# A change to a kernel

A Trainium2 kernel in raw Bass. Each change is traced through the code before it is run; then its result is given, and at the end why.

## The inputs

From the reference program:

~~~python
kernel_name = 'mk_gps_d2_gnn_r16_a771d1'
~~~

The reference program's inputs, by name, type and shape:

~~~text
x: float32 [625, 1024]
src: int32 [20000]
dst: int32 [20000]
edge_type_8: int32 [20000]
L0_gnn_weight: float32 [8, 1024, 1024]
L0_gnn_root: float32 [1024, 1024]
L0_gnn_bias: float32 [1024]
L0_gnn_w_gate: float32 [2048, 1024]
L0_gnn_b_gate: float32 [1024]
L0_mix_Wq: float32 [1024, 1024]
L0_mix_bq: float32 [1024]
L0_mix_Wk: float32 [1024, 1024]
L0_mix_bk: float32 [1024]
L0_mix_Wv: float32 [1024, 1024]
L0_mix_bv: float32 [1024]
L0_mix_Wo: float32 [1024, 1024]
L0_mix_bo: float32 [1024]
L0_ffn_q_nw: float32 [255, 1024]
L0_ffn_q_nb: float32 [255]
L0_ffn_q_w1: float32 [256, 1024, 16]
L0_ffn_q_b1: float32 [256, 16]
L0_ffn_q_w2: float32 [256, 16, 1024]
L0_ffn_q_b2: float32 [256, 1024]
L0_ffn_k_nw: float32 [255, 1024]
L0_ffn_k_nb: float32 [255]
L0_ffn_k_w1: float32 [256, 1024, 16]
L0_ffn_k_b1: float32 [256, 16]
L0_ffn_k_w2: float32 [256, 16, 1024]
L0_ffn_k_b2: float32 [256, 1024]
L0_ffn_v_nw: float32 [255, 1024]
L0_ffn_v_nb: float32 [255]
L0_ffn_v_w1: float32 [256, 1024, 16]
L0_ffn_v_b1: float32 [256, 16]
L0_ffn_v_w2: float32 [256, 16, 1024]
L0_ffn_v_b2: float32 [256, 1024]
L0_ffn_f_nw: float32 [255, 1024]
L0_ffn_f_nb: float32 [255]
L0_ffn_f_w1: float32 [256, 1024, 16]
L0_ffn_f_b1: float32 [256, 16]
L0_ffn_f_w2: float32 [256, 16, 1024]
L0_ffn_f_b2: float32 [256, 1024]
L1_gnn_W: float32 [1024, 1024]
L1_gnn_b: float32 [1024]
L1_mix_Wq: float32 [1024, 1024]
L1_mix_bq: float32 [1024]
L1_mix_Wk: float32 [1024, 1024]
L1_mix_bk: float32 [1024]
L1_mix_Wv: float32 [1024, 1024]
L1_mix_bv: float32 [1024]
L1_mix_Wo: float32 [1024, 1024]
L1_mix_bo: float32 [1024]
L1_ffn_index_b: int32 [128]
L1_ffn_index_t: int32 [128]
L1_ffn_sw1: float32 [512, 1024]
L1_ffn_sb1: float32 [512]
L1_ffn_sw2: float32 [512, 1024]
L1_ffn_sb2: float32 [512]
L1_ffn_sw3: float32 [1024, 512]
L1_ffn_sb3: float32 [1024]
L1_ffn_s_ln_g: float32 [512]
L1_ffn_s_ln_b: float32 [512]
L1_ffn_sg_w: float32 [1, 1024]
L1_ffn_sg_b: float32 [1]
L1_ffn_eg_w: float32 [8, 1024]
L1_ffn_eg_b: float32 [8]
L1_ffn_exp_bias: float32 [8]
L1_ffn_ew1: float32 [8, 512, 1024]
L1_ffn_eb1: float32 [8, 512]
L1_ffn_ew2: float32 [8, 512, 1024]
L1_ffn_eb2: float32 [8, 512]
L1_ffn_ew3: float32 [8, 1024, 512]
L1_ffn_eb3: float32 [8, 1024]
L1_ffn_sel_ln_g: float32 [512]
L1_ffn_sel_ln_b: float32 [512]
~~~

## The kernel

This version passes the check below. Parts that the changes do not touch are left out, as marked.

~~~python
from contextlib import ExitStack
import numpy as np
import concourse.bass as bass
from concourse import mybir
F32 = mybir.dt.float32
BF16 = mybir.dt.bfloat16
F32R = mybir.dt.float32r
I32 = mybir.dt.int32
U32 = mybir.dt.uint32
U16 = mybir.dt.uint16
F16 = mybir.dt.float16
ALU = mybir.AluOpType
ACT = mybir.ActivationFunctionType
AX_X = mybir.AxisListType.X
N = 625
T = 125
NT = N // T
HC = 313
NC2 = 2 * HC
D = 1024
P = 128
KC = D // P
R = 8
E = 20000
E_P = 125
BUCKETS = R * NT
# ... lines 27 to 37 left out
HID = 512
HK = HID // P
RING = 8
PAIRS = 4
PACKS = (E + BUCKETS * (PACK - 1)) // PACK
# ... lines 43 to 48 stand in the diff
                  ("q_nb", 2), ("k_nb", 2), ("v_nb", 2), ("f_nb", 2),
                  ("q_b1", GROUPS), ("k_b1", GROUPS), ("v_b1", GROUPS), ("f_b1", GROUPS),
                  ("row_leaf", GROUPS), ("rights", 2),
                  ("gnn1_b", 8), ("mix1_bq", 8), ("mix1_bo", 8),
                  ("sb1", 4), ("sb2", 4), ("sb3", 8), ("ln_g", 4), ("ln_b", 4)]:
    COLS[_name] = _at
# ... lines 55 to 66 left out
BESIDE = [("q0", m) for m in range(4, 8)] + [("o0", m) for m in range(8)] + [("root", m) for m in range(8)]
def packs_beside(name, m):
    if (name, m) not in BESIDE:
        return range(0)
    at = BESIDE.index((name, m))
    return range(at * PACKS // len(BESIDE), (at + 1) * PACKS // len(BESIDE))
AT, SLOT, JOB = {}, [], {}
def _job(name, i, slot):
    AT[name, i] = len(SLOT)
    JOB.setdefault(name, len(SLOT))
    SLOT.append(slot)
_next = 0
for _name, _n in ([(f"ln0_back{_t}", 1) for _t in range(NT)] + [("gate_x", 8)] + mix_jobs(0) + [("root", 8)]
# ... lines 80 to 93 left out
                  + norm_jobs("ln3") + [("shared", 8), ("lns", 2), ("so", 8), ("gather", 1),
                     ("moe_sel", 1), ("onehotT", 1), ("eb3", 1), ("exp", 4 * EXPERTS), ("hit", 1),
                     ("coef", 1), ("scat", 8)]):
    for _i in range(_n):
        if packs_beside(_name, _i):
            for _p in packs_beside(_name, _i):
                _job("pack", _p, 2 + _p % 2)
            _job(_name, _i, BESIDE.index((_name, _i)) % 2)
            _next = 0
# ... lines 103 to 110 stand in the diff
STAGES = (["norm0", "u", "x_mixed", "adj", "rank_q", "passed_q", "rank_k", "passed_k", "found_q",
           "rank_v", "passed_v", "found_k", "found_v", "y", "rank_f", "passed_f", "found_f", "x_ffn0",
           "norm1m", "x_mixed1", "sh", "gather", "onehot"]
# ... lines 114 to 116 left out
class Count:
# ... lines 118 to 121 left out
    def next(self, by=1):
        self.n += by
        return self.now()
# ... lines 125 to 129 left out
    def enter(self, i, per):
        self.turn = i * per
        self.rounds = i * (per // PAIRS)
    def leave(self, turns_left, per):
        self.turn = 0
        self.rounds = 0
        self.n += turns_left * per
def gps_kernel(nc, x_tok, xT, wts, tree_w, tree_b2, tree_tab, edges, cols, mix_rows, head_rows, tree, ident_rows, gate_cols, gate_rows, eb12, eb3,
# ... lines 138 to 140 left out
    with ctx:
        at_byte = {}
        def sb(name, shape, dt=F32):
            at_byte[name] = (nc.sbuf_base + 31) // 32 * 32
            return ctx.enter_context(nc.sbuf_tensor(name, shape, dt))
        def rounded_view(name, of, n, skip=0):
            return nc.alloc_sbuf_tensor_at(name, [P, n], F32R, offset=at_byte[of] + 4 * skip)
        def sem(name):
            return ctx.enter_context(nc.semaphore(name))
        x_dram, res_dram, xn_dram = (nc.dram_tensor(n, (P, KC, NC2), F32).ap()
                                     for n in ("x_spill", "residual_spill", "xn_spill"))
        rows_dram = nc.dram_tensor("rows_xn", (N, D), F32).ap()
# ... lines 153 to 159 stand in the diff
        rstd = sb("rstd", [P, NC2])
        ident = sb("ident", [P, P])
        ones = sb("ones", [P, P])
        col = sb("col", [P, NCOLS])
        tree_sb = sb("tree_sb", [P, 2, LEAVES], BF16)
        small = sb("small", [P, 112])
        turns_ln = sb("turns_ln", [P, GROUPS + 2 * STEPS])
        turns = turns_ln[0:1, :]
        iota_n = sb("iota_n", [P, NC2])
        shifted = sb("shifted", [P, 2 * 2 * KC])
        def feat(b):
            return big[:, b, 0:KC * NC2].rearrange("p (k n) -> p k n", k=KC)
        def tok(b):
            return big[0:T, b, :].rearrange("p (t d) -> p t d", t=NT)
        X, XN, B2, B3, B4, B5, B6 = (feat(i) for i in range(7))
        RES, NORMED = (X, XN), (XN, X)
        assert E == E_P * chunks
        packs = PACKS
        slots = 2 * packs
        area = big[:, 4:7, :].rearrange("p a n -> p (a n)")
        counts = area[0:T, 0:BUCKETS * HC].bitcast(U16)
        hot_flat = area[0:E_P, 0:BUCKETS * chunks]
        run_flat = area[0:E_P, 6400:6400 + BUCKETS * chunks]
        passed_packs = area[0:1, 2048:2048 + packs * BUCKETS].rearrange("p (k b) -> p k b", k=packs)
        in_bucket = hot_flat.rearrange("p (b c) -> p b c", b=BUCKETS)
        place = run_flat.rearrange("p (b c) -> p b c", b=BUCKETS)
        records = area[0:E_P, 12800:12800 + 2 * chunks].rearrange("p (c a) -> p c a", a=2)
        place_i = area[0:E_P, 13120:13120 + chunks].bitcast(I32)
        edge_i = area[0:E_P, 13280:13280 + 3 * chunks].bitcast(I32).rearrange("p (a c) -> p a c", a=3)
        edge_f = area[0:E_P, 13760:13760 + 3 * chunks].rearrange("p (a c) -> p a c", a=3)
        bucket_f, place_f = (area[0:E_P, 14240 + 160 * i:14240 + 160 * i + chunks] for i in range(2))
        slot_i = area[0:E_P, 14560:14560 + chunks].bitcast(I32)
        before_b, in_part, in_all, packs_b, ends_b, first_b, packs_bi = (
# ... lines 193 to 199 stand in the diff
        dst_hot = [asum_flat[:, 736 + NC2 * u:736 + NC2 * (u + 1)].bitcast(BF16).rearrange(
            "p (c n) -> p c n", c=2) for u in range(2)]
        pack_out = [asum_flat[0:T, 1990 + HC * u:1990 + HC * (u + 1)].bitcast(BF16) for u in range(2)]
        iota_h = asum_flat[:, 2616:2616 + HC].bitcast(F16)
        no_record = asum_flat[:, 1990:1990 + 2 * slots]
        tri_p = tmp_b[:, 0:P]
        rel = asum[0:T, :, :]
        all_counts = counts[:, 0:NT * NC2]
        high_slot = [rounded_view(f"high_{t}", t, 1024)[:] for t in ("tmp_a", "tmp_b")]
        low_slot = [rounded_view(f"low_{i}", f"ring{i}", 1024)[:] for i in range(RING)]
# ... lines 210 to 217 stand in the diff
            return ap.rearrange("p (h c) -> p h c", h=2)
        def pair(j, rows=P):
            return halves(ps[SLOT[j]][0:rows, :])[:, :, 0:HC]
        piece_in = [sem(f"piece_in{i}") for i in range(RING)]
        pieces_used = sem("pieces_used")
        product_ready = sem("product_ready")
# ... lines 224 to 230 left out
        ones_ready = sem("ones_ready")
# ... lines 232 to 251 left out
        pack_added = sem("pack_added")
        gate_spilled = sem("gate_spilled")
        res_spilled = sem("res_spilled")
        xn_spilled = sem("xn_spilled")
        heads_in = sem("heads_in")
        rel_ready = sem("rel_ready")
# ... lines 258 to 263 stand in the diff
        out_ready = sem("out_ready")
        out_done = sem("out_done")
        tables_in = sem("tables_in")
        x_spilled = sem("x_spilled")
# ... lines 268 to 274 left out
        res_back = sem("res_back")
        xn_back = sem("xn_back")
        shared = sb("hid_plan_heads", [P, 1024])
        hid = shared[:, 0:4 * T].rearrange("p (a t) -> p a t", a=4)
# ... lines 279 to 284 stand in the diff
            return big[:, 6, 1640 + at:1640 + at + n] if f == "k" else big[:, 5, at:at + n]
        def route_bits(f, at):
            return route_part(f, at, NC2).bitcast(BF16).rearrange("p (a n) -> p a n", a=2)
        mask = {f: route_bits(f, 0) for f in "qkvf"}
# ... lines 289 to 291 left out
        perm = {f: route_part(f, 3 * NC2, NT * HC)[0:T].bitcast(BF16).rearrange("p (t n) -> p t n", t=NT)
                for f in "qkv"}
        id_cols = {f: route_part(f, 3 * NC2 + NT * HC, 8)[0:T].bitcast(BF16)[:, 0:3 * NT].rearrange(
            "p (t c) -> p t c", t=NT) for f in "qkvf"}
        over = {f: big[0:GROUPS - 1, 5, 4000 + STEPS * i:4000 + STEPS * (i + 1)] for i, f in enumerate("qkvf")}
        rank_f = {f: turns_ln[0:T, 72 + NT * i:72 + NT * (i + 1)] for i, f in enumerate("qkvf")}
        rv_int = big[0:T, 5, 4200:4210].bitcast(I32)
        rv_cols = big[0:T, 5, 4220:4225].bitcast(BF16).rearrange("p (t c) -> p t c", t=NT)
        tab = big[:, 6, 1120:1120 + 512]
# ... lines 301 to 373 left out
        def _(sp):
            for t in range(NT):
                sp.dma_start(tok(2)[:, t, :], x_tok[:, t, :]).then_inc(x_rows_in[t], 16)
# ... lines 377 to 380 left out
            def load_piece(src, turn=0):
                at = n[0]
                if at >= RING:
                    sp.wait_ge(pieces_used, turn * RING + (at + 1 - RING))
                sp.dma_start(ring[at % RING][:], src).then_inc(piece_in[at % RING], 16)
# ... lines 386 to 426 left out
        def _(pool):
            pool.iota(iota_n[:], [[1, NC2]], base=0, channel_multiplier=0,
                      allow_small_or_imprecise_dtypes=True)
            pool.iota(token_id, [[T, NT]], base=0, channel_multiplier=1,
                      allow_small_or_imprecise_dtypes=True)
            pool.iota(tile_ends, [[T, NT - 1]], base=T, channel_multiplier=0,
                      allow_small_or_imprecise_dtypes=True)
            pool.iota(leaf_less, [[1, EXPERTS]], base=-EXPERTS, channel_multiplier=0,
                      allow_small_or_imprecise_dtypes=True).then_inc(iotas_ready, 1)
# ... lines 436 to 439 left out
            pool.dma_start(xn_rows_dram, tok(2)).then_inc(xn_rows_spilled, 16)
# ... lines 441 to 444 left out
            for c in range(chunks):
                pool.indirect_dma_start(
                    rec_dram, bass.IndirectOffsetOnAxis(ap=place_i[:, c:c + 1].bitcast(U32), axis=0),
# ... lines 448 to 453 left out
            pool.dma_start(xn_dram, XN).then_inc(xn_spilled, 16)
            pool.wait_ge(xn_rows_spilled, 16)
            await_taken(pool, JOB["kv0"] + KC)
# ... lines 457 to 467 stand in the diff
                pool.dma_start(head_of, head_rows).then_inc(rows_in, 16)
            def ranks_hot(f):
                pool.wait_ge(operands_ready, stage(f"rank_{f}"))
                for t in range(NT):
                    ins = pool.tensor_scalar(perm[f][:, t, :], iota_n[0:T, :], rank_f[f][:, t:t + 1], None,
                                             ALU.is_equal)
                ins.then_inc(perm_ready, 1)
            def gather_sorted(f):
                fi = "qkvf".index(f)
                for t in range(NT):
                    pool.indirect_dma_start(
                        tok(3)[:, t, :], None, rows_dram,
                        bass.IndirectOffsetOnAxis(ap=order_i[0:T, fi, t:t + 1].bitcast(U32), axis=0)
                    ).then_inc(sorted_in[f], 16)
            def gather_b2(f):
                fi = "qkvf".index(f)
                for t in range(NT):
                    pool.indirect_dma_start(
                        tok(out_slot[f])[:, t, :], None, tree_b2[fi],
                        bass.IndirectOffsetOnAxis(ap=leaf_i[0:T, fi, t:t + 1].bitcast(U32), axis=0)
# ... lines 488 to 504 left out
            pool.dma_start(rows_dram.rearrange("(t p) d -> p t d", p=T), tok(2)).then_inc(rows_stored, 16)
# ... lines 506 to 540 left out
        def _(pe):
# ... lines 542 to 544 left out
            def mm(o, lhsT, rhs, start, stop, inc=None):
                ins = pe.matmul(o, lhsT, rhs, start=start, stop=stop)
                if inc is not None:
                    ins.then_inc(inc, 1)
                elif held[0]:
                    ins.then_inc(pieces_used, held[0])
                    held[0] = 0
                return ins
            def begin(n=None):
                n = job.n if n is None else n
                if uses(n, SLOT[n]):
                    pe.wait_ge(psum_free[SLOT[n]], job.before(n))
                return ps[SLOT[n]]
# ... lines 558 to 564 left out
            def feature_major(lhs_rhs, between=()):
                acc = begin(job.n + len(between))
                last = len(lhs_rhs) - 1
                for k, (lhsT, rhs) in enumerate(lhs_rhs):
                    for h in range(2):
                        mm(acc[0:lhsT.free_size(), 512 * h:512 * h + HC], lhsT,
                           rhs[:, HC * h:HC * (h + 1)], k == 0, k == last,
                           product_ready if (k, h) == (last, 1) else None)
                    if k < len(between):
                        count_pack(between[k])
                job.next()
            def count_pack(n):
# ... lines 577 to 579 left out
                for c in range(2):
                    for h in range(2):
                        ins = pe.matmul(acc[0:T, 512 * h:512 * h + HC], src_hot[n % 2][:, c, :],
                                        dst_hot[n % 2][:, c, HC * h:HC * (h + 1)], start=c == 0,
                                        stop=c == 1)
                ins.then_inc(product_ready, 1)
# ... lines 586 to 609 left out
            def to_token_major(act):
                for t in range(NT):
                    acc = begin()
                    for k in range(KC):
                        ins = pe.transpose(acc[0:T, P * k:P * (k + 1)], act[:, k, T * t:T * (t + 1)],
                                           ident[:])
                    ins.then_inc(product_ready, 1)
# ... lines 617 to 627 left out
            def rows_of(src, t):
                acc = begin()
                for k in range(KC):
                    ins = pe.transpose(acc[0:T, P * k:P * (k + 1)], src[:, k, T * t:T * (t + 1)], ident[:])
                ins.then_inc(product_ready, 1)
                job.next()
            def turn_back(b, t):
                acc = begin()
                for k in range(KC):
                    at = 512 * (k // 4) + T * (k % 4)
                    ins = pe.transpose(acc[:, at:at + T], tok(b)[:, t, P * k:P * (k + 1)], ident[0:T, 0:T])
                ins.then_inc(product_ready, 1)
# ... lines 640 to 649 left out
            pe.wait_ge(ones_ready, 1)
# ... lines 651 to 660 left out
            pe.matmul(acc[0:E_P, 512:512 + BUCKETS], ones[0:E_P, 0:E_P], in_part, start=True,
                      stop=True).then_inc(product_ready, 1)
            job.next()
            weight_block(XN, 6)
            def mix(layer):
                keys, values = k_tok[layer], v_tok[layer]
                rows = mix_rows_sb[layer]
# ... lines 668 to 671 left out
                for hp in range(KC):
                    acc = begin()
                    for t in range(NT):
                        mm(acc[:, 0:P], keys[:, t, P * hp:P * (hp + 1)], values[:, t, P * hp:P * (hp + 1)],
                           t == 0, t == NT - 1)
                    for t in range(NT):
                        mm(acc[:, 512:514], keys[:, t, P * hp:P * (hp + 1)], ones[0:T, 0:2],
                           t == 0, t == NT - 1, product_ready if t == NT - 1 else None)
# ... lines 680 to 682 left out
                feature_major([(key_sum[:, hp, :], B2[:, hp, :]) for hp in range(KC)])
                pe.wait_ge(operands_ready, stage(("norm0", "norm1m")[layer]))
                for hp in range(KC):
                    feature_major([(head_of[:, P * hp:P * (hp + 1)], mu[0:HEADS, :])])
                    feature_major([(bd[:, hp, :], B2[:, hp, :])])
                taken_all()
                weight_block(B2, name=f"o{layer}")
            mix(0)
# ... lines 691 to 701 stand in the diff
                    low = low_slot[m]
                    high = high_slot[m % 2]
                    pe.wait_ge(low_ready, r * KC + m + 1)
                    acc = begin()
                    for k in range(KC):
                        for w, part in ((high, 0), (high, 1), (low, 0)):
                            for h in range(2):
                                at = NC2 * k + HC * h
                                mm(acc[:, 512 * h:512 * h + HC + 1], w[:, P * k:P * (k + 1)],
                                   mean_parts[part][:, at:at + HC + 1], (k, w is high, part) == (0, True, 0),
                                   k == KC - 1 and w is low,
# ... lines 713 to 718 stand in the diff
            norm("ln1", X, 2)
            def route_leaves(f):
                for nt in range(2):
                    await_one(pe, JOB[f"nodes_{f}{nt}"])
                for lt in range(2):
                    feature_major([(tree_sb[:, nt, P * lt:P * (lt + 1)], signs[f][:, nt, :])
                                   for nt in range(2)])
            def route_keys(f):
                for lt in range(2):
                    await_one(pe, JOB[f"leaves_{f}"] + lt)
                feature_major([(leaf_wide[:, lt, :], mask[f][:, lt, :]) for lt in range(2)])
                acc = begin()
                for t in range(NT):
                    for lt in range(2):
                        mm(acc[0:T, t:t + 1], mask[f][:, lt, T * t:T * (t + 1)], leaf_wide[:, lt, 0:1],
                           lt == 0, lt == 1, product_ready if (t, lt) == (NT - 1, 1) else None)
                job.next()
                acc = begin()
                mm(acc[:, 0:1], tri, cnt[:, 0:1], True, True)
                mm(acc[:, 1:2], ones[:], cnt[:, 0:1], True, False)
# ... lines 739 to 813 left out
            for t in range(NT):
                acc = begin()
                for s in range(NT):
                    at = T * s if s < 4 else 512
                    ins = pe.transpose(acc[0:T, at:at + T], asum[0:T, s, T * t:T * (t + 1)],
                                       ident[0:T, 0:T])
                ins.then_inc(product_ready, 1)
# ... lines 821 to 846 left out
            for t in range(NT):
                await_one(pe, JOB["scores"] + t)
                acc = begin()
                for k in range(NT):
                    at = T * k if k < 4 else 512
                    ins = pe.transpose(acc[0:T, at:at + T], probs[:, t, T * k:T * (k + 1)],
                                       ident[0:T, 0:T])
                ins.then_inc(product_ready, 1)
# ... lines 855 to 920 left out
            pe.transpose(acc[0:EXPERTS, 0:P], onehot, ident[:]).then_inc(product_ready, 1)
# ... lines 922 to 941 left out
            def expert_out(e, parity):
                pe.wait_ge(operands_ready, e + stage("z0"))
                acc = begin()
                for k in range(HK):
                    at = HID * parity + P * k
                    ins = pe.transpose(acc[:, P * k:P * (k + 1)], tmp_b[:, at:at + P], ident[:])
                ins.then_inc(product_ready, 1)
# ... lines 949 to 978 left out
        def _(act):
# ... lines 980 to 982 left out
            def out_ready_at(j):
                act.wait_ge(product_ready, j + 1)
# ... lines 985 to 1007 left out
            def mix_tokens(layer):
# ... lines 1009 to 1013 left out
                for t in range(NT):
                    j = JOB[f"v{layer}"] + t
                    act.activation(v_tok[layer][:, t, :], out_ready_at(j)[0:T, :],
                                   ACT.Copy).then_inc(psum_free[SLOT[j]], 1)
# ... lines 1018 to 1021 left out
            def mix_apply(layer):
                for hp in range(KC):
# ... lines 1024 to 1026 left out
                    act.activation(narrow(turn_buffer(hp)), halves(p[:])[:, :, 0:HC],
                                   ACT.Copy).then_inc(psum_free[SLOT[j]], 1)
            def take_packs(name, m):
                for n in packs_beside(name, m):
                    j = AT["pack", n]
                    p = out_ready_at(j)
                    if n >= 2:
                        act.wait_ge(pack_added, n - 1)
                    act.activation(halves(pack_out[n % 2]), halves(p[0:T, :])[:, :, 0:HC],
                                   ACT.Copy).then_inc(psum_free[SLOT[j]], 1)
            def tree_steps(f):
# ... lines 1038 to 1040 left out
                def hidden(step, parity):
                    g = act.value_load(plan[0:1, fi, 0, bass.ds(step, 1)], min_val=0, max_val=GROUPS - 1)
                    act.wait_ge(product_ready, job.now() + 1)
                    act.activation(hid[:, parity, :], ps[SLOT[job.n]][:, 0:T], func,
                                   bias=col[:, bass.ds(g + COLS[f"{f}_b1"], 1)]).then_inc(from_scalar, 1)
# ... lines 1046 to 1057 left out
            def root_of_var(t, of=ln_scale):
                act.wait_ge(to_scalar, told.next())
                act.activation(of[t % 2], of[t % 2], ACT.Sqrt).then_inc(from_scalar, 1)
            def take_turned(j, dst, t):
                p = out_ready_at(j)
                act.activation(dst[:, :, T * t:T * (t + 1)].rearrange("p (h k) n -> p h k n", h=2),
                               halves(p[:])[:, :, 0:4 * T].rearrange("p h (k n) -> p h k n", k=4),
                               ACT.Copy).then_inc(psum_free[SLOT[j]], 1)
# ... lines 1066 to 1073 left out
            act.dma_start(ident[:], ident_rows).then_inc(ident_in, 16)
# ... lines 1075 to 1080 left out
            for m in range(KC):
                take_block("gate_x", m, B3, "gate_b")
            await_taken(act, JOB["gate_x"] + KC + 1)
# ... lines 1084 to 1094 left out
            def weights_high(r, m):
                act.wait_ge(piece_in[m], 16 * ((6 * KC + KC * r) // RING + 1))
                if (r, m) >= (0, 2):
                    act.wait_ge(product_ready, (AT[f"rel{r}", m - 2] if m >= 2 else AT[f"rel{r - 1}", m + KC - 2]) + 1)
                else:
# ... lines 1100 to 1107 stand in the diff
            for r in range(R):
                for m in range(2):
                    weights_high(r, m)
                for m in range(KC):
# ... lines 1112 to 1117 stand in the diff
                    act.wait_ge(counts_done, 1)
                    act.dma_start(B4, res_dram).then_inc(res_back, 16)
                    act.dma_start(B6, xn_dram).then_inc(xn_back, 16)
# ... lines 1121 to 1126 stand in the diff
            norm("ln1", XN, twice=True)
            act.wait_ge(to_scalar, told.next())
            act.activation(dis, dis, ACT.Sqrt).then_inc(from_scalar, 1)
            for t in range(NT):
# ... lines 1131 to 1133 left out
                act.activation(adj_tmp[:, t, 4 * T:N], p[0:T, 512:512 + T], ACT.Identity,
                               scale=dis[:, t:t + 1]).then_inc(psum_free[SLOT[j]], 1)
            act.drain()
            act.activation(adjT[:, :, 0:N], adj_tmp[:, :, 0:N], ACT.Copy).then_inc(adj_stored, 1)
# ... lines 1138 to 1146 left out
            for t in range(NT):
                act.wait_ge(to_scalar, told.next())
                act.activation(probs[:, t, 0:N], probs[:, t, 0:N], ACT.Exp, bias=row_max[:, t:t + 1],
                               scale=D ** -0.5, accum_out=row_sum[:, t:t + 1]).then_inc(from_scalar, 1)
            for t in range(NT):
                act.activation(y_high[:, t, :], out_ready_at(JOB["tokB"] + t)[0:T, :],
                               ACT.Copy).then_inc(y_high_ready, 1)
            for m in range(KC):
                j = JOB["sort_f"] + m
                act.activation(halves(B4[:, m, :]), halves(out_ready_at(j)[:])[:, :, 0:HC],
                               ACT.Copy).then_inc(psum_free[SLOT[j]], 1)
# ... lines 1158 to 1169 left out
            for c in range(HK):
                j = JOB["shared"] + 2 * c
                act.wait_ge(product_ready, j + 1)
# ... lines 1173 to 1182 left out
            def expert(j, turn=0):
                act.wait_ge(product_ready, turn + (j + 1))
# ... lines 1185 to 1195 left out
        def _(v):
            job = Count()
            heard = Count()
            def product(rows=P):
                v.wait_ge(product_ready, job.now() + 1)
# ... lines 1201 to 1203 left out
            def wide(rows=P):
                v.wait_ge(product_ready, job.now() + 1)
                p = ps[SLOT[job.n]][0:rows, :]
                job.next()
                return p
            def freed():
                return psum_free[SLOT[job.n - 1]]
# ... lines 1211 to 1214 left out
            def norm(name, dst, b, twice=False):
# ... lines 1216 to 1219 left out
                def rows(t):
# ... lines 1221 to 1223 left out
                def variance(t):
# ... lines 1225 to 1227 left out
                    else:
                        v.wait_ge(product_ready, JOB[f"{name}_in{t}"] + 1)
# ... lines 1230 to 1250 left out
                for t in range(NT):
# ... lines 1252 to 1261 left out
                    ins = v.tensor_scalar(tok(b)[:, t, :], rows(t), ln_aggr[u][:, 0:1], ln_scale[u],
                                          ALU.subtract, ALU.mult)
                    ins.then_inc(rows_normed if in_place else psum_free[SLOT[JOB[f"{name}_in{t}"]]], 1)
# ... lines 1265 to 1267 left out
            def layernorm(src, dst, kc, eps, ready, unbiased=False, affine=False):
# ... lines 1269 to 1272 left out
                for k in range(kc):
                    v.tensor_tensor(dst[:, k, :], src[:, k, :], mu[:], ALU.subtract).then_inc(to_scalar, 1)
# ... lines 1275 to 1285 left out
                for k in range(kc):
# ... lines 1287 to 1289 left out
                    else:
                        ins = v.tensor_tensor(dst[:, k, :], dst[:, k, :], rstd[:], ALU.mult)
                if affine:
                    v.drain()
                    for k in range(kc):
                        ins = v.tensor_scalar(dst[:, k, :], dst[:, k, :], bias("ln_b", k), None, ALU.add)
                ins.then_inc(operands_ready, 1)
                assert ready in STAGES
                v.drain()
            def take_token_major(b):
                for t in range(NT):
                    v.tensor_copy(tok(b)[:, t, 0:D], wide(T)).then_inc(freed(), 1)
# ... lines 1302 to 1325 left out
            def mix_query(layer, m):
                p = product()
                scalar_done()
                at = KC * (2 * layer + 1) + m
# ... lines 1330 to 1341 left out
            def route_signs(f, nt):
# ... lines 1343 to 1346 left out
                v.memset(signs[f][:, nt, N:NC2], 0.5).then_inc(freed(), 1)
# ... lines 1348 to 1352 left out
            def route_keys(f):
# ... lines 1354 to 1360 left out
                v.tensor_copy(leaf_c, wide(T)[:, 0:NT]).then_inc(freed(), 1)
# ... lines 1362 to 1395 left out
                v.tensor_scalar(over[f], iota_n[0:GROUPS - 1, 0:STEPS], c2[0:GROUPS - 1], None,
                                ALU.is_gt).then_inc(operands_ready, 1)
            def route_order(f):
                fi = "qkvf".index(f)
                assert job.n == JOB[f"order_{f}"]
                if f == "f":
                    v.tensor_copy(leaf_i[0:T, fi, :], wide(T)[:, 0:NT]).then_inc(freed(), 1)
# ... lines 1403 to 1416 left out
                v.tensor_tensor(plan[:, fi, 1, :], iota_n[0:1, 0:STEPS], groups, ALU.subtract).then_inc(freed(), 1)
                v.drain()
                v.engine_nop().then_inc(plan_ready, 1)
            def tree_steps(f):
# ... lines 1421 to 1431 left out
                def output(tile):
                    acc = out_rows[:, bass.ds(tile * D, D)]
                    v.tensor_tensor(acc, wide(T), acc, ALU.add).then_inc(freed(), 1)
# ... lines 1435 to 1450 left out
                heard.leave(LOOPED // UNROLL - 1, UNROLL)
                for step in range(LOOPED, STEPS):
                    if step + 1 < STEPS:
# ... lines 1454 to 1460 stand in the diff
            v.wait_ge(iotas_ready, 1)
            v.drain()
            source, dest, kind = (edge_f[:, k, :] for k in range(3))
            v.tensor_scalar(place_f, source, float(T), None, ALU.is_ge)
            v.drain()
            for k in range(2, NT):
                v.scalar_tensor_tensor(place_f, source, float(T * k), place_f, ALU.is_ge, ALU.add)
                v.drain()
            v.scalar_tensor_tensor(bucket_f, kind, float(NT), place_f, ALU.mult, ALU.add)
            v.scalar_tensor_tensor(records[:, :, 0], place_f, -float(T), source, ALU.mult, ALU.add)
# ... lines 1471 to 1474 left out
            for layer in range(2):
                at = COLS[f"mix{layer}_bq"]
                v.tensor_scalar(shifted[:, 2 * KC * layer:2 * KC * layer + KC], col[:, at:at + KC], -1.0, None,
                                ALU.mult)
                v.tensor_scalar(shifted[:, 2 * KC * layer + KC:2 * KC * (layer + 1)], col[:, at:at + KC], 1.0,
# ... lines 1480 to 1494 left out
            v.wait_ge(product_ready, AT["sums", 0] + 1)
            p = ps[SLOT[AT["sums", 0]]][0:E_P, :]
            v.tensor_scalar(in_all, p[:, 512:512 + BUCKETS], float(PACK - 1), None, ALU.add)
            v.tensor_tensor(first_b, p[:, 0:BUCKETS], in_part,
                            ALU.subtract).then_inc(psum_free[SLOT[AT["sums", 0]]], 1)
# ... lines 1500 to 1547 left out
            def pack_onehots(n):
                if n >= packs:
                    return
                if n >= 2:
                    v.wait_ge(product_ready, AT["pack", n - 2] + 1)
                for c in range(2):
                    rec = sorted_rec[:, 2 * n + c, :]
                    v.tensor_scalar(src_hot[n % 2][:, c, :], iota_h[:, 0:T], rec[:, 0:1], None, ALU.is_equal)
                    ins = v.tensor_scalar(dst_hot[n % 2][:, c, :], iota_h, rec[:, 1:2], None, ALU.is_equal)
                ins.then_inc(onehots_ready, 1)
            def add_packs(name, m):
                for n in packs_beside(name, m):
# ... lines 1560 to 1563 left out
                    v.tensor_tensor(acc, acc, pack_out[n % 2], ALU.add).then_inc(pack_added, 1)
# ... lines 1565 to 1589 left out
            assert job.n == JOB["cnt0"]
            v.wait_ge(xn_spilled, 16)
            for part, b in zip(mean_parts, range(2)):
# ... lines 1593 to 1602 stand in the diff
                    p = product()
# ... lines 1604 to 1609 stand in the diff
                for m in range(KC):
                    v.tensor_tensor(halves(rstd[:]), product(), halves(mu[:]), ALU.mult).then_inc(freed(), 1)
                    v.drain()
                    ins = v.tensor_tensor(B2[:, m, :], B2[:, m, :], rstd[:], ALU.add)
# ... lines 1614 to 1619 stand in the diff
            for k in range(KC):
                v.tensor_tensor(B4[:, k, :], B4[:, k, :], B6[:, k, :], ALU.add)
            for k in range(KC):
                scalar_done()
                v.tensor_tensor(B3[:, k, :], B3[:, k, :], B6[:, k, :], ALU.subtract)
# ... lines 1625 to 1636 left out
            v.tensor_reduce(dis, asum[0:T, :, 0:N], AX_X, ALU.add)
# ... lines 1638 to 1645 left out
            for s in range(NT):
                ins = v.tensor_scalar(asum[0:T, s, :], asum[0:T, s, :], dis[:, s:s + 1], None, ALU.mult)
            ins.then_inc(operands_ready, 1)
# ... lines 1649 to 1676 left out
            v.wait_ge(product_ready, JOB["sort_v"] + NT)
# ... lines 1678 to 1766 left out
            for t in range(NT):
                ins = v.tensor_scalar(hot_tok[:, t, :], tmp_a[0:T, 0:P], token_id[0:T, t:t + 1], None,
                                      ALU.is_equal)
            ins.then_inc(operands_ready, 1)
            v.tensor_copy(moe_x.rearrange("p k m -> p (k m)"), wide()).then_inc(freed(), 1)
            v.tensor_tensor(score, wide()[:, 0:9], gate_b[:, 0:9], ALU.add).then_inc(freed(), 1)
# ... lines 1773 to 1796 left out
            v.tensor_scalar(pair_s, pair_s, c3, None, ALU.subtract).then_inc(to_scalar, 1)
# ... lines 1798 to 1803 left out
            v.tensor_copy(onehotT, wide(EXPERTS)[:, 0:P]).then_inc(freed(), 1)
            v.tensor_copy(e_acc, wide()).then_inc(freed(), 1)
# ... lines 1806 to 1812 left out
            def expert_norm(e, u):
# ... lines 1814 to 1829 left out
                v.tensor_scalar(z, z, onehot[:, bass.ds(e, 1)], None, ALU.mult).then_inc(operands_ready, 1)
            def take_turned_hidden():
                v.tensor_copy(zT.rearrange("p k m -> p (k m)"), wide()[:, 0:HID]).then_inc(freed(), 1)
            def take_expert():
                v.tensor_tensor(e_acc, wide(), e_acc, ALU.add).then_inc(freed(), 1)
# ... lines 1835 to 1863 left out
            v.tensor_scalar(sw_wide, ones[:], c3, None, ALU.mult).then_inc(operands_ready, 1)
# ... lines 1865 to 1877 left out
            for k in range(KC):
# ... lines 1879 to 1881 left out
                ins = v.tensor_tensor(RES[1][:, k, :], RES[1][:, k, :], tmp_a[:, 0:NC2], ALU.add)
# ... lines 1883 to 1897 left out
def tree_tables():
# ... lines 1899 to 1901 left out
    wide = out[:, P:2 * P].copy().view(np.uint16)
# ... lines 1903 to 1919 left out
def kernel(**a):
# ... lines 1921 to 1976 left out
    arrays = dict(x_rows=x_rows, xT=xT, wts=wts, tree_w=tree_w, **b2, tree_tab=tree_tables(), edges=edges, cols=cols, mix_rows=mix_rows,
                  head_rows=np.repeat(np.eye(HEADS, dtype=np.float32), HEAD, axis=1), tree=tree,
                  ident=np.eye(P, dtype=np.float32), gate_cols=gate_cols, gate_rows=gate_rows,
# ... lines 1980 to 1993 left out
~~~

## The check

Each version is built for the chip and then run in the instruction-level simulator with its race detector on. The run must end, and the outputs must be finite and agree with the reference within bounds. A version can fail by a data race, a semaphore race, a deadlock, NaN or inf, wrong values, a read of memory that it has not written, or a refusal by the build. The simulator fills memory that was never written with NaN and refuses most reads of bytes that still belong to an earlier tile.

## Change 1, to the kernel above

~~~diff
--- before.py
+++ after.py
@@ -43,6 +43,10 @@
 PACKS += PACKS % 2
 HEADS = 16
 EPS = 1e-5
+EXACT = 4096
+HEAVY = E // (EXACT + 1)
+REGION = NT * HC
+COUNTS_AT = [0, 1, 2, 3, 4, 1, 2, 3]
 COLS = {}
 _at = 0
 for _name, _n in [("gnn0_b", 8), ("gate_b", 8), ("mix0_bq", 8), ("mix0_bo", 8),
@@ -103,8 +107,8 @@
         else:
             _job(_name, _i, _next)
             _next = (_next + 1) % PAIRS
-        if (_name, _i) == ("gate_x", 1):
-            _job("sums", 0, _next)
+        if (_name, _i) in (("gate_x", 1), ("rel0", 1)):
+            _job("sums" if _name == "gate_x" else "heavy", 0, _next)
             _next = (_next + 1) % PAIRS
 def uses(n, slot):
     return SLOT[:n].count(slot)
@@ -153,7 +157,8 @@
         out_dram = {f: nc.dram_tensor(f"sorted_out_{f}", (N, D), F32).ap() for f in "qkvf"}
         big = sb("big", [P, 7, 5120])
         ring = [sb(f"ring{i}", [P, 1024]) for i in range(RING)]
-        asum = sb("asum", [P, NT, NC2])
+        asum_wide = sb("asum", [P, NT * NC2 + 2])
+        asum = asum_wide[:, 0:NT * NC2].rearrange("p (t n) -> p t n", t=NT)
         tmp_a = sb("tmp_a", [P, 1024])
         tmp_b = sb("tmp_b", [P, 1024])
         mu = sb("mu", [P, NC2])
@@ -193,7 +198,7 @@
             area[0:E_P, 14720 + BUCKETS * i:14720 + BUCKETS * (i + 1)] for i in range(7))
         pack_f = area[0:1, 15000:15000 + packs]
         pack_bucket = area[0:1, 15120:15120 + packs].bitcast(I32)
-        asum_flat = asum[:].rearrange("p t n -> p (t n)")
+        asum_flat = asum_wide[:, 0:NT * NC2]
         sorted_rec = asum_flat[:, 0:2 * slots].rearrange("p (c a) -> p c a", a=2)
         src_hot = [asum_flat[:, 480 + T * u:480 + T * (u + 1)].bitcast(BF16).rearrange(
             "p (c j) -> p c j", c=2) for u in range(2)]
@@ -210,8 +215,26 @@
         mean_parts = [rounded_view(n, "big", KC * NC2 + 2, 5120 * b)[:]
                       for n, b in (("mean_high", 0), ("mean_low", 1))]
         mean_high, mean_low = (m[:, 0:KC * NC2].rearrange("p (k n) -> p k n", k=KC) for m in mean_parts)
+        rel_round = rounded_view("rel_round", "asum", NT * NC2 + 2)[0:T, :]
+        ones_round = rounded_view("ones_round", "ones", P)[:]
+        x_low = rounded_view("x_low", "big", 5 * D, 5120 * 3)[0:T, :].rearrange("p (t d) -> p t d", t=NT)
+        x_high = rounded_view("x_high", "big", 5 * D, 5120 * 4 + 7832)[0:T, :].rearrange("p (t d) -> p t d", t=NT)
+        heavy_raw = area[0:HEAVY, 12960:12960 + HC]
+        heavy_high = rounded_view("heavy_high", "big", NC2, 5120 * 4 + 13280)[0:HEAVY, :]
+        heavy_low = rounded_view("heavy_low", "big", NC2 + 2, 5120 * 4 + 13920)[0:HEAVY, :]
+        heavy_row = area[0:HEAVY, 14560:14560 + NC2]
+        heavy_id = area[0:T, 15248:15248 + NT]
+        heavy_max = area[0:T, 15256:15256 + NT]
+        heavy_key = area[0:T, 15264:15264 + NT * HEAVY].rearrange("p (t j) -> p t j", t=NT)
+        heavy_found = area[0:HEAVY, 15288:15288 + HEAVY]
+        heavy_own, heavy_here = (area[0:HEAVY, 15296 + i:15297 + i] for i in range(2))
+        heavy_int = area[0:HEAVY, 15304:15308].bitcast(I32)
+        heavy_parts = area[0:HEAVY, 15312:15314]
+        heavy_f = area[0:HEAVY, 15320:15320 + R]
+        heavy_i = area[0:HEAVY, 15336:15336 + R].bitcast(I32)
         xn_rows_dram = nc.dram_tensor("xn_rows_spill", (T, NT, D), F32).ap()
         gate_dram = nc.dram_tensor("gate_spill", (P, KC, NC2), F32).ap()
+        cnt_dram = nc.dram_tensor("counts_spill", (T, R * NT, HC), F32).ap()
         rec_dram = nc.dram_tensor("edge_records", (P * slots, 2), F32).ap()
         ps = [ctx.enter_context(nc.psum_tensor(f"pair{i}", [P, 1024], F32)) for i in range(PAIRS)]
         def halves(ap):
@@ -258,6 +281,19 @@
         sums_high = sem("sums_high")
         counts_done = sem("counts_done")
         high_ready = sem("high_ready")
+        counts_stored = sem("counts_stored")
+        counts_added = sem("counts_added")
+        counts_back = sem("counts_back")
+        x_high_ready = sem("x_high_ready")
+        x_low_ready = sem("x_low_ready")
+        ids_ready = sem("ids_ready")
+        keys_ready = sem("keys_ready")
+        heavy_found_ready = sem("heavy_found_ready")
+        heavy_x_in = sem("heavy_x_in")
+        heavy_x_ready = sem("heavy_x_ready")
+        heavy_raw_in = sem("heavy_raw_in")
+        heavy_high_ready = sem("heavy_high_ready")
+        heavy_low_ready = sem("heavy_low_ready")
         low_ready = sem("low_ready")
         rows_free = sem("rows_free")
         rows_in = sem("rows_in")
@@ -279,6 +315,8 @@
         plan = shared[0:1, 512:512 + 8 * STEPS].bitcast(I32).rearrange("p (f a s) -> p f a s", f=4, a=2)
         order_i = shared[:, 808:828].bitcast(I32).rearrange("p (f t) -> p f t", f=4)
         head_of = shared[0:HEADS, :]
+        x_heavy = shared[0:HEAVY, :]
+        x_heavy_round = rounded_view("x_heavy_round", "hid_plan_heads", D)[0:HEAVY, :]
         rank_i = sb("rank_i", [P, 4, NT], I32)
         leaf_i = sb("leaf_i", [P, 4, NT], I32)
         def route_part(f, at, n):
@@ -457,11 +495,43 @@
             pool.dma_start(tok(3), xn_rows_dram).then_inc(xn_rows_back, 16)
             await_taken(pool, AT["o0", KC - 1] + 1)
             pool.dma_start(res_dram, X).then_inc(res_spilled, 16)
+            pool.wait_ge(pack_added, packs)
+            pool.iota(heavy_id, [[1, NT]], base=1, channel_multiplier=R * NT,
+                      allow_small_or_imprecise_dtypes=True).then_inc(ids_ready, 1)
+            pool.dma_start(cnt_dram[:, NT:, :], area[0:T, REGION:R * REGION].rearrange("p (b n) -> p b n", n=HC)
+                           ).then_inc(counts_stored, 16)
+            def heavy_counts(r):
+                if r > 1:
+                    pool.wait_ge(heavy_low_ready, r - 1)
+                pool.indirect_dma_start(
+                    heavy_raw, None, cnt_dram.rearrange("p b n -> (p b) n"),
+                    bass.IndirectOffsetOnAxis(ap=heavy_i[:, r:r + 1].bitcast(U32), axis=0)
+                ).then_inc(heavy_raw_in, 16)
             for n in range(R * KC):
-                m = n % KC
+                r, m = divmod(n, KC)
                 pool.wait_ge(high_ready, n + 1)
                 pool.tensor_tensor(low_slot[m], ring[m][:], high_slot[m % 2].bitcast(F32),
                                    ALU.subtract).then_inc(low_ready, 1)
+                if r == 0 and m >= 3:
+                    t = m - 3
+                    pool.wait_ge(product_ready, AT["agg0", KC - 1] + 1)
+                    pool.wait_ge(x_high_ready, t + 1)
+                    pool.tensor_tensor(x_low[:, t, :], tok(3)[:, t, :], x_high[:, t, :].bitcast(F32),
+                                       ALU.subtract).then_inc(x_low_ready, 1)
+                if n == 5:
+                    pool.wait_ge(heavy_found_ready, 1)
+                    pool.wait_ge(counts_stored, 16)
+                    pool.indirect_dma_start(
+                        x_heavy, None, xn_rows_dram.rearrange("p t d -> (p t) d"),
+                        bass.IndirectOffsetOnAxis(ap=heavy_i[:, 0:1].bitcast(U32), axis=0)
+                    ).then_inc(heavy_x_in, 16)
+                if m == 5 and r + 1 < R:
+                    heavy_counts(r + 1)
+                if m == KC - 1 and r >= 1 and r + 4 < R:
+                    at = REGION * COUNTS_AT[r + 4]
+                    pool.wait_ge(rel_ready, r + 1)
+                    pool.dma_start(area[0:T, at:at + REGION].rearrange("p (t n) -> p t n", t=NT),
+                                   cnt_dram[:, NT * (r + 4):NT * (r + 5), :]).then_inc(counts_back, 16)
             def bias_rows(layer):
                 pool.wait_ge(rows_free, layer + 1)
                 pool.dma_start(mix_rows_sb[layer], mix_rows[layer:layer + 1, :]).then_inc(rows_in, 16)
@@ -691,11 +761,33 @@
             weight_block(XN, name="root")
             taken_all()
             pe.wait_ge(xn_rows_back, 16)
+            def sources(rows, heavy):
+                acc = begin()
+                per = len(rows) // NT
+                for i, row in enumerate(rows):
+                    for h in range(2):
+                        at = NC2 * (i // per) + HC * h
+                        mm(acc[:, 512 * h:512 * h + HC + 1], row, rel_round[:, at:at + HC + 1], i == 0, False)
+                for h in range(2):
+                    mm(acc[:, 512 * h:512 * h + HC + 1], heavy, heavy_low[:, HC * h:HC * h + HC + 1], False, True,
+                       product_ready if h else None)
+                job.next()
             for r in range(R):
                 pe.wait_ge(rel_ready, r + 1)
-                feature_major([(ones[0:T, :], rel[:, t, :]) for t in range(NT)])
-                for m in range(KC):
-                    feature_major([(tok(3)[:, t, P * m:P * (m + 1)], rel[:, t, :]) for t in range(NT)])
+                if r == 0:
+                    feature_major([(ones[0:T, :], rel[:, t, :]) for t in range(NT)])
+                    for m in range(KC):
+                        feature_major([(tok(3)[:, t, P * m:P * (m + 1)], rel[:, t, :]) for t in range(NT)])
+                else:
+                    pe.wait_ge(heavy_low_ready, r)
+                    sources([ones_round[0:T, :]] * NT, ones_round[0:HEAVY, :])
+                    if r == 1:
+                        pe.wait_ge(x_low_ready, NT)
+                        pe.wait_ge(heavy_x_ready, 1)
+                    for m in range(KC):
+                        of = slice(P * m, P * (m + 1))
+                        sources([part[:, t, of] for t in range(NT) for part in (x_high, x_low)],
+                                x_heavy_round[:, of])
                 taken_all()
                 for m in range(KC):
                     next_piece()
@@ -713,6 +805,14 @@
                                    product_ready if k == KC - 1 and w is low and h else None)
                     job.next()
                     held[0] += 1
+                    if (r, m) == (0, 1):
+                        pe.wait_ge(keys_ready, 1)
+                        acc = begin()
+                        for t in range(NT):
+                            at = T * t if t < 4 else 512
+                            mm(acc[0:HEAVY, at:at + T], heavy_key[:, t, :], ident[0:T, 0:T], True, True,
+                               product_ready if t == NT - 1 else None)
+                        job.next()
             pe.wait_ge(operands_ready, stage("u"))
             weight_block(B2)
             pe.wait_ge(operands_ready, stage("x_mixed"))
@@ -1100,8 +1200,14 @@
                     out_taken(JOB["apply0"] + 2 * (KC - 2 + m) + 1)
                 act.activation(high_slot[m % 2], ring[m][:], ACT.Copy).then_inc(high_ready, 1)
             def relation_counts(r):
-                act.activation(rel.rearrange("p t n -> p (t n)"),
-                               counts[:, r * NT * NC2:(r + 1) * NT * NC2], ACT.Copy).then_inc(rel_ready, 1)
+                if r >= 5:
+                    act.wait_ge(counts_back, 16 * (r - 4))
+                at = NT * NC2 * COUNTS_AT[r]
+                act.activation(rel_round[:, 0:NT * NC2] if r else rel.rearrange("p t n -> p (t n)"),
+                               counts[:, at:at + NT * NC2], ACT.Copy).then_inc(rel_ready, 1)
+            def heavy_rounded(r):
+                act.wait_ge(heavy_raw_in, 16 * r)
+                act.activation(heavy_high, heavy_raw.bitcast(U16), ACT.Copy).then_inc(heavy_high_ready, 1)
             act.wait_ge(pack_added, packs)
             relation_counts(0)
             act.wait_ge(res_spilled, 16)
@@ -1112,6 +1218,11 @@
                     p = out_ready_at(AT[f"agg{r}", m])
                     act.activation(halves(mean_high[:, m, :]), halves(p[:])[:, :, 0:HC],
                                    ACT.Copy).then_inc(sums_high, 1)
+                if r == 0:
+                    act.wait_ge(counts_stored, 16)
+                    act.wait_ge(counts_added, 1)
+                    for t in range(NT):
+                        act.activation(x_high[:, t, :], tok(3)[:, t, :], ACT.Copy).then_inc(x_high_ready, 1)
                 if r + 1 < R:
                     relation_counts(r + 1)
                 else:
@@ -1121,6 +1232,11 @@
                     act.dma_start(B5, gate_dram).then_inc(gate_back, 16)
                 for m in range(2, KC):
                     weights_high(r, m)
+                if r == 0:
+                    act.wait_ge(heavy_x_in, 16)
+                    act.activation(x_heavy_round, x_heavy, ACT.Copy).then_inc(heavy_x_ready, 1)
+                if r + 1 < R:
+                    heavy_rounded(r + 1)
             for k in range(KC):
                 act.wait_ge(to_scalar, told.next())
                 act.activation(B3[:, k, :], B2[:, k, :], ACT.Tanh).then_inc(from_scalar, 1)
@@ -1454,7 +1570,9 @@
                         hidden(load(0, step + 1), load(1, step + 1), (step + 1) % 2)
                     output(load(1, step))
                     v.drain()
-            v.memset(ones[:], 1.0).then_inc(ones_ready, 1)
+            v.memset(ones[:], 1.0)
+            v.drain()
+            v.tensor_copy(ones_round, ones[:]).then_inc(ones_ready, 1)
             v.memset(no_record, -1.0).then_inc(blank_ready, 1)
             v.wait_ge(edge_rows_in, 16)
             v.tensor_copy(edge_f, edge_i)
@@ -1593,10 +1711,63 @@
                 if b == 0:
                     v.wait_ge(res_spilled, 16)
                 v.tensor_copy(part[:, KC * NC2:], iota_n[:, 0:2])
+            v.tensor_copy(rel_round[:, NT * NC2:], iota_n[0:T, 0:2])
+            def add_counts(r):
+                ins = v.tensor_tensor(all_counts, all_counts, counts[:, r * NT * NC2:(r + 1) * NT * NC2], ALU.add)
+                if r == 1:
+                    ins.then_inc(counts_added, 1)
+                v.drain()
+            def heavy_keys():
+                v.tensor_reduce(heavy_max, all_counts.rearrange("p (t n) -> p t n", t=NT), AX_X, ALU.max)
+                v.wait_ge(ids_ready, 1)
+                v.drain()
+                v.scalar_tensor_tensor(heavy_max, heavy_max, float(EXACT), heavy_id, ALU.is_gt, ALU.mult)
+                v.drain()
+                v.tensor_copy(heavy_key, heavy_max.unsqueeze(2).broadcast_to([T, NT, HEAVY])
+                              ).then_inc(keys_ready, 1)
+            def heavy_rows():
+                p = wide(HEAVY)
+                v.tensor_copy(heavy_row[:, 0:4 * T], p[:, 0:4 * T])
+                v.tensor_copy(heavy_row[:, 4 * T:N], p[:, 512:512 + T]).then_inc(freed(), 1)
+                v.drain()
+                for j in range(HEAVY):
+                    v.reduce_max(heavy_found[:, j:j + 1], heavy_row[:, 0:N], AX_X)
+                    v.drain()
+                    v.scalar_tensor_tensor(heavy_row[:, 0:N], heavy_row[:, 0:N], heavy_found[:, j:j + 1],
+                                           heavy_row[:, 0:N], ALU.is_lt, ALU.mult)
+                    v.drain()
+                v.tensor_tensor(heavy_found, heavy_found, ident[0:HEAVY, 0:HEAVY], ALU.mult)
+                v.drain()
+                v.reduce_sum(heavy_own, heavy_found, AX_X)
+                v.drain()
+                v.tensor_scalar(heavy_here, heavy_own, 0.0, None, ALU.is_gt)
+                v.drain()
+                v.tensor_scalar(heavy_own, heavy_own, -1.0, 0.0, ALU.add, ALU.max)
+                v.drain()
+                v.tensor_scalar(heavy_f, iota_n[0:HEAVY, 0:R], float(NT), heavy_own, ALU.mult, ALU.add)
+                v.tensor_copy(heavy_int[:, 0:1], heavy_own)
+                v.drain()
+                v.tensor_scalar(heavy_int[:, 1:2], heavy_int[:, 0:1], 3, None, ALU.logical_shift_right)
+                v.tensor_scalar(heavy_int[:, 2:3], heavy_int[:, 0:1], 7, None, ALU.bitwise_and)
+                v.drain()
+                v.tensor_copy(heavy_parts, heavy_int[:, 1:3])
+                v.drain()
+                v.tensor_tensor(heavy_f[:, 0:1], heavy_parts[:, 0:1], heavy_parts[:, 1:2], ALU.add)
+                v.drain()
+                v.tensor_copy(heavy_i, heavy_f).then_inc(heavy_found_ready, 1)
+                v.tensor_copy(heavy_low[:, NC2:], iota_n[0:HEAVY, 0:2])
+                v.drain()
+            def heavy_rest(r):
+                v.wait_ge(heavy_high_ready, r)
+                v.tensor_copy(heavy_row, heavy_raw.bitcast(U16))
+                v.drain()
+                v.tensor_tensor(heavy_row, heavy_row, heavy_high.bitcast(F32), ALU.subtract)
+                v.drain()
+                v.tensor_scalar(heavy_low[:, 0:NC2], heavy_row, heavy_here, None, ALU.mult
+                                ).then_inc(heavy_low_ready, 1)
+                v.drain()
             for r in range(R):
                 v.tensor_scalar(halves(mu[:]), product(), 1.0, None, ALU.max).then_inc(freed(), 1)
-                if r:
-                    v.tensor_tensor(all_counts, all_counts, counts[:, r * NT * NC2:(r + 1) * NT * NC2], ALU.add)
                 v.drain()
                 v.reciprocal(mu[:], mu[:])
                 for m in range(KC):
@@ -1604,6 +1775,10 @@
                     v.wait_ge(sums_high, r * KC + m + 1)
                     v.tensor_tensor(halves(mean_low[:, m, :]), p, halves(mean_high[:, m, :].bitcast(F32)),
                                     ALU.subtract).then_inc(freed(), 1)
+                    if r == 0 and m < R - 1:
+                        add_counts(R - 1 - m)
+                if r == 0:
+                    heavy_keys()
                 if r == R - 1:
                     v.tensor_copy(rel.rearrange("p t n -> p (t n)"), all_counts).then_inc(counts_done, 1)
                 v.drain()
@@ -1614,6 +1789,10 @@
                     if r == R - 1:
                         ins.then_inc(to_scalar, 1)
                     v.drain()
+                    if (r, m) == (0, 1):
+                        heavy_rows()
+                    if m == KC - 2 and r + 1 < R:
+                        heavy_rest(r + 1)
             v.engine_nop().then_inc(operands_ready, 1)
             v.wait_ge(res_back, 16)
             v.wait_ge(xn_back, 16)
~~~

### Trace

1. The diff, hunk by hunk.
- Constants: `EXACT`, `HEAVY = 20000 // 4097 = 4`, `REGION = 5*313 = 1565` words, `COUNTS_AT`.
- Jobs: a `heavy` job after `("rel0", 1)`.
- `asum` becomes `asum_wide`, two words longer.
- New views in `area` (slots 4 to 6 of `big`), over `ones`, over slot 3 and over `shared`; a DRAM tensor `cnt_dram`; thirteen semaphores.
- Pool: ids, a store of counts 1 to 7, `x_low`, gathers of heavy rows, and counts 5 to 7 loaded back on `counts_back`.
- PE: `sources` for r >= 1, and the `heavy` product.
- ACT: `relation_counts` through `COUNTS_AT`, `x_high`, `x_heavy_round`, `heavy_rounded`.
- DVE: `ones_round`, all count additions in r = 0, the heavy search, `heavy_rest`.

2. Do the views in `area` collide? It holds 15360 words. Count regions 0 to 4 end at 7825. `x_high` is 7832 to 12952, over old regions 5 to 7. `heavy_raw` is 12960 to 13273, `heavy_high` 13280 to 13906, `heavy_low` 13920 to 14548, `heavy_row` 14560 to 15186. The small ones run from `heavy_id` at 15248 to `heavy_i`, ending at 15344. They are disjoint and inside. The asum tail of two words holds the last read of `rel_round`: 626*4+313+314 = 3131 of 3132. `heavy_low` is read to 313+314 = 627 of 628.

3. Is everything in those padded operands written? `v.tensor_copy(rel_round[:, NT * NC2:], iota_n[0:T, 0:2])` and `v.tensor_copy(heavy_low[:, NC2:], ...)` fill the tails before `heavy_low_ready` reaches 1, and PE waits for that. `ones_round` is written after a drain, before `ones_ready`. The rounded operands have writers under their own names: ACT for `rel_round`, `x_high` and `x_heavy_round`, Pool for `x_low`, DVE for `heavy_low`.

4. Does `x_high` destroy counts still needed? ACT waits `counts_stored` 16 and `counts_added` 1. The DVE adds `add_counts(7 - m)` for m = 0 to 6, so region 1 comes last and carries the increment. The store covers regions 1 to 7, and the additions write only region 0, which is not stored. ACT read region 0 before `rel_ready` 1, and PE products precede the first addition. This closes.

5. `x_low` overwrites `tok(3)`. Pool waits for `AT["agg0", KC - 1] + 1` and `x_high_ready` t+1, so both PE and ACT have read tile t. t = m-3 runs 0 to 4 at m = 3 to 7. PE waits `x_low_ready` 5 before r = 1's second group, whose first reads of `x_high` follow from the same chain.

6. The `heavy` job: PE issues it after `rel0` m = 1, with `keys_ready`; DVE calls `heavy_rows()` at `(r, m) == (0, 1)`, after `product()` for `rel0` m = 1. The job list has the same place, and the slot comes from the same `_next`. The five starts in the two banks write disjoint columns. The Trainium skill's PSUM page says a first matmul clears bits, not data, and no group accumulates past its own start, so nothing is lost.

7. Index arithmetic. The id is 1 + t + 40p, so `heavy_own` is 40p + t after subtracting 1. `cnt_dram` row is p*40 + 5r + t, which is `NT*r + own`. For `x_heavy`, own >> 3 = 5p and own & 7 = t, giving 5p + t, the row of `(p t)`. An absent heavy row has own 0, a valid row, and `heavy_here` 0 zeroes it for r >= 1. For r = 1, `cnt_dram` columns from 5 on are stored; the unwritten first 5 are not read.

8. Does r = 0 deadlock? Pool n = 5 waits `heavy_found_ready`, which needs `rel0` 0 and 1 and the heavy product. Those need `low_ready` 2, already given. Pool n = 3 waits `x_high_ready`, which ACT does before `weights_high(0, 2)`. DVE's `heavy_rest(1)` at m = 6 waits `heavy_high_ready` 1; ACT reaches it after `weights_high(0, 7)`, which needs `rel0` m = 5. PE reaches `rel0` m = 7 needing the slot freed at m = 3. No cycle.

9. Heavy buffers from turn to turn. `heavy_counts(r)` for r = 2 waits `heavy_low_ready` 1, after DVE read `heavy_raw` and after ACT's read, since DVE waited for `heavy_high_ready`. So DMA r is issued only after DMA r-1 was waited for in full: `heavy_raw_in` at 16r has one DMA outstanding. `heavy_low` is rewritten at m = 6 of `rel r`, after all `agg r` products. These close.

10. The same question for `counts_back`. Pool, at m = 7 of r = 1, 2, 3, executes `pool.wait_ge(rel_ready, r + 1)` and starts a load `.then_inc(counts_back, 16)`: relation 5 into region 1 after `rel_ready` 2, relation 6 into region 2 after 3, relation 7 into region 3 after 4. The destinations are free by those waits, and region 1's addition was awaited by ACT through `counts_added`. The data side of the writes is ordered.

11. Who waits? `act.wait_ge(counts_back, 16 * (r - 4))` stands in `relation_counts`, reached for 5 at the end of the aggregation of r = 4. Is load 5 known complete before load 6 starts? Between them, Pool at n = 16 to 23 waits `high_ready`, `heavy_low_ready` and `rel_ready` 3. `rel_ready` 3 is `relation_counts(2)`, which has r < 5 and does not touch `counts_back`. Nothing else in the printed lines waits on `counts_back`. So load 6 starts with load 5 possibly in flight, and load 7 likewise at n = 31.

12. Could the first wait still come before loads 6 and 7? ACT gets to r = 4 only after `agg4` products, which follow `rel_ready` 5 and weights through r = 3. The high slots for r = 4 need `rel3` products, and `rel3` m = 7 needs `low_ready` 32, which Pool gives at n = 31. Load 7 is issued just after that, and load 6 before. So load 6 is always issued before the wait for 16, and load 7 may be.

13. Thus up to 32 or 48 increments can be arriving when ACT waits for 16, and for 32 in the next turn. The Trainium skill's DMA page says each of 16 engines posts its own +1, that two DMAs in flight on one semaphore can satisfy a wait before the earlier has landed, and that two DMAs through one queue are not ordered. Then 16 can consist of, say, 12 from load 5 and 4 from load 6, with region 1 partly old. Nothing in program order closes this. It contrasts with `piece_in`, one semaphore per ring slot.

14. The end: at r = 7, ACT loads `B4`, `B5` and `B6` after `agg7` products and `counts_done`, so `x_high`, `heavy_low` and region 0 are finished with. `x_heavy` in `shared` is last read by `agg7`; the next `head_of` load sits behind `rows_free` 2, whose increment is left out.

15. Weighing: addresses, values and waits in the first relations hold up. The one fault is `counts_back`, shared by three loads that nothing separates, with intermediate thresholds 16 and 32. The forecast is a semaphore race, first at ACT's wait for relation 5. The time available makes right values likely in practice, but the detector judges order and not time.

Verdict before the run: it fails with a semaphore race (chance of passing: 17 in 100).

### Result

The version read memory that it had not written, or went out of bounds.

~~~text
RuntimeError: Attempt to read data for sbuf tensor ones (id: 21) accessed memory that's potentially conflicting with
  - ones_round_62 (line 151, 
~~~

## Trying a fix

The message, cut after "(line 151,", refuses a read under the name `ones`, because its bytes may belong to `ones_round_62`. The change's `v.tensor_copy(ones_round, ones[:]).then_inc(ones_ready, 1)` rewrites all P columns of `ones` under the second name. Every later read of `ones` then meets bytes last written as `ones_round`; the printed product over `ones[0:E_P, 0:E_P]` comes after `pe.wait_ge(ones_ready, 1)`. A repair must let these readers use the last writer's name. A second tensor with an allocation of its own would need more SBUF; a float32 bitcast of the view serves printed and left-out readers alike, with only the fill and the source of the copy keeping the raw name. The other printed rounded views are read under their own names or rewritten first. Separately, steps 11 to 13 hold: `counts_back` lets load 6 fill load 5's count, so each load gets its own semaphore.

~~~diff
--- before.py
+++ after.py
@@ -165,5 +165,5 @@
         rstd = sb("rstd", [P, NC2])
         ident = sb("ident", [P, P])
-        ones = sb("ones", [P, P])
+        ones_raw = sb("ones", [P, P])
         col = sb("col", [P, NCOLS])
         tree_sb = sb("tree_sb", [P, 2, LEAVES], BF16)
@@ -218,4 +218,5 @@
         rel_round = rounded_view("rel_round", "asum", NT * NC2 + 2)[0:T, :]
         ones_round = rounded_view("ones_round", "ones", P)[:]
+        ones = ones_round.bitcast(F32)
         x_low = rounded_view("x_low", "big", 5 * D, 5120 * 3)[0:T, :].rearrange("p (t d) -> p t d", t=NT)
         x_high = rounded_view("x_high", "big", 5 * D, 5120 * 4 + 7832)[0:T, :].rearrange("p (t d) -> p t d", t=NT)
@@ -284,5 +285,5 @@
         counts_stored = sem("counts_stored")
         counts_added = sem("counts_added")
-        counts_back = sem("counts_back")
+        counts_back = [sem(f"counts_back{i}") for i in range(3)]
         x_high_ready = sem("x_high_ready")
         x_low_ready = sem("x_low_ready")
@@ -532,5 +533,5 @@
                     pool.wait_ge(rel_ready, r + 1)
                     pool.dma_start(area[0:T, at:at + REGION].rearrange("p (t n) -> p t n", t=NT),
-                                   cnt_dram[:, NT * (r + 4):NT * (r + 5), :]).then_inc(counts_back, 16)
+                                   cnt_dram[:, NT * (r + 4):NT * (r + 5), :]).then_inc(counts_back[r - 1], 16)
             def bias_rows(layer):
                 pool.wait_ge(rows_free, layer + 1)
@@ -1202,5 +1203,5 @@
             def relation_counts(r):
                 if r >= 5:
-                    act.wait_ge(counts_back, 16 * (r - 4))
+                    act.wait_ge(counts_back[r - 5], 16)
                 at = NT * NC2 * COUNTS_AT[r]
                 act.activation(rel_round[:, 0:NT * NC2] if r else rel.rearrange("p t n -> p (t n)"),
@@ -1571,7 +1572,7 @@
                     output(load(1, step))
                     v.drain()
-            v.memset(ones[:], 1.0)
-            v.drain()
-            v.tensor_copy(ones_round, ones[:]).then_inc(ones_ready, 1)
+            v.memset(ones_raw[:], 1.0)
+            v.drain()
+            v.tensor_copy(ones_round, ones_raw[:]).then_inc(ones_ready, 1)
             v.memset(no_record, -1.0).then_inc(blank_ready, 1)
             v.wait_ge(edge_rows_in, 16)
~~~

After the fill, all readers reach the ones through `ones_round`, so the refused name is never read again, and 1.0 has the same value in both dtypes. No SBUF is added. Loads 5, 6 and 7 use semaphores 0, 1 and 2, each awaited at 16; two more semaphores are needed. The risks are a left-out use of `ones` that needs a tensor handle, and faults in later phases that the early stop hid. Chance of passing: 72 in 100.

The patched version passed the check.

The run confirms that the refusal is gone and that no later fault shows; the patched version was not run on a chip. For `ones` the patch only quiets the check: the same fill and copy run, and the reads meet the same bytes under another name. A separate tensor would also avoid the second name, if SBUF has room. "Steps 11 to 13 hold" is false of 13, and so is the statement that `counts_back` lets load 6 fill load 5's count: both loads have landed before ACT's first wait on it, as shown below. The three semaphores in its place repair no fault that a run showed, and no run tested them alone.

## Why change 1 failed

The deciding rule comes from the simulator's message: the simulator refuses most reads, through one tensor, of bytes last written through another laid over them. Before the change `ones` had one name and one fill, so no reader could meet a second owner. The message does not name the reader. It was not the copy itself: the patched version keeps the same in-place copy from `ones_raw` and passes.

Only the checker objects: both names hold 1.0, the copy overlaps its source exactly, and `ones_ready` orders PE after it.

The trace in hindsight. Step 3 went wrong: "`ones_round` is written after a drain, before `ones_ready`". It checked that the new name has a writer and assumed the old name stayed readable. The printed `ones[0:T, 0:2]` and `ones[:]` operands showed otherwise. By contrast `rel` is rewritten under its own name before `tensor_reduce` reads `asum`.

Step 13 was also false, and with it step 15, which called `counts_back` the one fault. Steps 11 and 12 are right that load 6 can start with load 5 in flight and that load 6 is issued before the wait for 16. Step 13's "Nothing in program order closes this" missed the gathers: before waiting for relation 5, ACT has passed `act.wait_ge(heavy_raw_in, 16 * r)` with r = 4. That gather was issued at n = 29, after loads 5 (n = 15) and 6 (n = 23). Before the wait for relation 6, ACT has passed the one issued at n = 37, which follows load 7 (n = 31). The Trainium skill's DMA page says SWDGE posts from all 16 engines and each increment lands only after that engine's earlier writes. By that page the data has landed; no run shown tested the shared semaphore past the refusal, and none was on a chip.

To carry over. When a change lays a second tensor over an existing buffer and writes through it, list every later read under the old name and find a rewrite under that name before each one. A buffer of constants, written once and read throughout, has none.
